# A change to a kernel

A Trainium2 kernel in raw Bass. Each change is traced through the code before it is run; then its result is given, and at the end why.

## The inputs

From the reference program:

~~~python
kernel_name = 'mk_early_fusion_d1_tok_img1024_r4_fcc297'
~~~

The reference program's inputs, by name, type and shape:

~~~text
x: float32 [32, 96, 96, 3]
txt: float32 [32, 77, 256]
L0_tok_W: float32 [256, 768]
L0_tok_b: float32 [256]
L0_attn_Wq: float32 [256, 256]
L0_attn_Wk: float32 [256, 256]
L0_attn_Wv: float32 [256, 256]
L0_attn_Wo: float32 [256, 256]
L0_ffn_phi_w: float32 [2048, 256]
L0_ffn_phi_b: float32 [2048]
L0_ffn_expert_w: float32 [64, 256, 256]
L0_ffn_expert_b: float32 [64, 256]
~~~

## The kernel

This version passes the check below. Parts that the changes do not touch are left out, as marked.

~~~python
import numpy as np
import concourse.bass as bass
from concourse import mybir
from contextlib import ExitStack
F32 = mybir.dt.float32
F32R = mybir.dt.float32r
ALU = mybir.AluOpType
ACT = mybir.ActivationFunctionType
AX_X = mybir.AxisListType.X
BATCH, PATCHES, WORDS, C = 32, 36, 77, 256
T = PATCHES + WORDS
TOKENS = BATCH * T
PDIM = 16 * 16 * 3
KP = PDIM // 128
KC = C // 128
HEADS, DH = 16, 16
EXPERTS, SLOTS = 64, 32
E = EXPERTS * SLOTS
EB = E // 128
# ... lines 20 to 22 left out
GH = 4
GROUPS = HEADS // GH
FULL_TILES = TOKENS // 128
SHORT = TOKENS - FULL_TILES * 128
TILES = FULL_TILES + 1
COMBINE_RING = 4
TG = 4
class Count:
    def __init__(self, k, per, rest):
        self.k, self.per, self.rest = k, per, rest
    def __add__(self, n):
        return Count(self.k, self.per, self.rest + n)
    __radd__ = __add__
    def __sub__(self, n):
        return self + -n
    def __mul__(self, n):
        return Count(self.k, self.per * n, self.rest * n)
    __rmul__ = __mul__
def val(n):
# ... lines 42 to 68 stand in the diff
                if i == 0:
                    sp.dma_start(px[:, 0], patches[0]).then_inc(px_in[0], 16)
# ... lines 71 to 115 stand in the diff
    sem = lambda name: lasting.enter_context(nc.semaphore(f"attend_{name}"))
    h_in = [sb(f"h_in{i}", [T, C]) for i in range(2)]
    h_res = [sb(f"h_res{i}", [T, C]) for i in range(2)]
    h_out = [sb(f"h_out{i}", [T, C]) for i in range(2)]
    cos = sb("cos", [T, DH])
    sin = sb("sin", [T, DH])
    stats, mv, rstd = sb("stats", [T, 6]), sb("mv", [T, 2]), sb("rstd", [T, 1])
    power, eps = sb("power", [T, 1]), sb("eps", [T, 1])
    xn = [sb(f"xn{i}", [T, C]) for i in range(2)]
    xt_hi = [sb(f"xt_hi{i}", [128, KC, T], F32R) for i in range(2)]
    xt_lo = [sb(f"xt_lo{i}", [128, KC, T], F32R) for i in range(2)]
    rope_a, rope_b = sb("rope_a", [T, 2 * HEADS, DH]), sb("rope_b", [T, 2 * HEADS, DH])
    stack = [sb(f"stack{i}", [T, 2, HEADS, 32]) for i in range(2)]
# ... lines 129 to 135 left out
    on = sb("on", [T, GROUPS, GH, DH])
    ont_hi = sb("ont_hi", [128, KC, T], F32R)
    ont_lo = sb("ont_lo", [128, KC, T], F32R)
    phi_hi, phi_lo = phi_parts
    phi_raw, phi_drop = sb("phi_raw", [128, KC, E]), sb("phi_drop", [128, E])
    PIECES = 4
    piece = lambda t, i: t[:].rearrange("p k e -> p (k e)")[:, i * KC * E // PIECES:(i + 1) * KC * E // PIECES]
# ... lines 143 to 153 left out
    tables_in = sem("tables_in")
    phi_in, phi_sub_ok, phi_hi_ok, phi_lo_ok = sem("phi_in"), sem("phi_sub_ok"), sem("phi_hi_ok"), sem("phi_lo_ok")
    h_ld = [sem("h_ld0"), sem("h_ld1")]
    hr_ld = [sem("hr_ld0"), sem("hr_ld1")]
    h2_out = [sem("h2_out0"), sem("h2_out1")]
    consts, values_clear, pads_ok, stack_clear = sem("consts"), sem("values_clear"), sem("pads_ok"), sem("stack_clear")
    stats_ok, mv_ok, xn_ok = sem("stats_ok"), sem("mv_ok"), sem("xn_ok")
    var_ok, rstd_ok = sem("var_ok"), sem("rstd_ok")
    xt_ps_ok, xt_hi_ok, xt_lo_ok = sem("xt_ps_ok"), sem("xt_hi_ok"), sem("xt_lo_ok")
    qk_ok, rope_ok, stack_ok = sem("qk_ok"), sem("rope_ok"), sem("stack_ok")
    q_ps_ok, q_ok, k_ps_ok, k_ok = sem("q_ps_ok"), sem("q_ok"), sem("k_ps_ok"), sem("k_ok")
    v_ps_ok, v_ok = sem("v_ps_ok"), sem("v_ok")
    score_ok, max_ok, qmax_ps_ok, qmax_ok = sem("score_ok"), sem("max_ok"), sem("qmax_ps_ok"), sem("qmax_ok")
    shifted_ok, exp_ok, pv_ok, ot_ok = sem("shifted_ok"), sem("exp_ok"), sem("pv_ok"), sem("ot_ok")
    o_ps_ok, rz_ok, on_ok = sem("o_ps_ok"), sem("rz_ok"), sem("on_ok")
    ont_ps_ok, ont_hi_ok, ont_lo_ok = sem("ont_ps_ok"), sem("ont_hi_ok"), sem("ont_lo_ok")
    wo_ok, h2_ok = sem("wo_ok"), sem("h2_ok")
# ... lines 171 to 180 stand in the diff
                step(Count(k, 2, c), lambda n, c=c: Count(k, 1, (c + n) // 2), c % 2, [True] * 6)
        for b in range(BATCH - 3, BATCH + 2):
            straight(b)
            follow(eng, b)
    def sync(sp, follow):
# ... lines 186 to 195 stand in the diff
        sp.dma_start(phi_raw[112:127, 1], phi[113:128, 1]).then_inc(phi_in, 16)
        sp.dma_start(phi_raw[127:128, 1], slot_bias).then_inc(phi_in, 16)
        def step(b, half, par, flags):
            normalises, projects, turns, scores, finishes, adds = flags
            if normalises and (not isinstance(b, int) or b + 5 < BATCH):
                sp.wait_ge(xn_ok, val(b + 4))
                load(h_in, h_ld, b + 5, 1 - par)
            if adds:
                sp.wait_ge(h2_ok, val(b - 1))
                sp.dma_start(h2[bass.ds(val((b - 2) * T), T), :], h_out[par][:]).then_inc(h2_out[par], 16)
# ... lines 206 to 211 stand in the diff
                step(Count(k, 2, c), None, c % 2, [True] * 6)
        for b in range(BATCH - 5, BATCH + 2):
            step(b, None, b % 2, [0 <= b + n < BATCH for n in (3, 2, 1, 0, -1, -2)])
            follow(sp, b)
    def vector(dve, follow):
        nc.vector.memset(eps[:], EPS)
        nc.vector.memset(power[:], -0.5).then_inc(consts, 1)
        for i in range(2):
            nc.vector.memset(vp[i][:], 0.0).then_inc(values_clear, 1)
        dve.wait_ge(values_clear, 2)
        for i in range(2):
            nc.vector.memset(vp[i][:, :, DH:DH + 1], 1.0).then_inc(pads_ok, 1)
        def step(b, half, par, flags):
# ... lines 225 to 238 left out
            if adds:
                dve.wait_ge(wo_ok, val(b - 1))
                dve.wait_ge(v_ok, val(b + 2) if turns else BATCH)
                dve.wait_ge(hr_ld[par], val(32 * (half(-2) + 1)))
                if not isinstance(b, int) or b >= 4:
                    dve.wait_ge(h2_out[par], val(16 * half(-2)))
                nc.vector.tensor_tensor(h_out[par][:], wo_ps, h_res[par][:], ALU.add).then_inc(h2_ok, 1)
            if normalises:
# ... lines 247 to 252 left out
                nc.vector.tensor_scalar(xn[1 - par][:], h_in[1 - par][:], mv[:, 0:1], rstd[:], ALU.subtract,
                                        ALU.mult).then_inc(xn_ok, 1)
            if projects:
                dve.wait_ge(tables_in, 32)
# ... lines 257 to 259 left out
                nc.vector.tensor_tensor(rope_a[:], qk3, cos[:].unsqueeze(1).broadcast_to([T, 2 * HEADS, DH]),
                                        ALU.mult)
                for e in range(2):
                    last = nc.vector.tensor_tensor(
                        rope_b[:].rearrange("p h (i e) -> p h i e", e=2)[:, :, :, e],
                        qk3.rearrange("p h (i e) -> p h i e", e=2)[:, :, :, 1 - e],
                        sin[:].rearrange("p (i e) -> p i e", e=2)[:, :, e].unsqueeze(1).broadcast_to(
                            [T, 2 * HEADS, DH // 2]), ALU.mult)
                last.then_inc(rope_ok, 1)
            if finishes:
                dve.wait_ge(ont_hi_ok, val(b))
                dve.wait_ge(xt_hi_ok, val(b + 4) if normalises else BATCH)
                nc.vector.tensor_tensor(ont_lo[:], ont_ps, ont_hi[:].bitcast(F32), ALU.subtract).then_inc(ont_lo_ok, 1)
            if normalises:
                dve.wait_ge(xt_hi_ok, val(b + 4))
# ... lines 275 to 281 stand in the diff
        pool.wait_ge(stack_clear, 2)
        for i in range(2):
            nc.gpsimd.memset(stack[i][:, 1, :, DH:DH + 1], 1.0).then_inc(stack_clear, 1)
        pool.wait_ge(consts, 1)
        pool.wait_ge(stack_clear, 4)
        def step(b, half, par, flags):
            normalises, projects, turns, scores, finishes, adds = flags
            if normalises:
                pool.wait_ge(mv_ok, val(b + 4))
                nc.gpsimd.tensor_tensor(mv[:, 1:2], mv[:, 1:2], eps[:], ALU.add).then_inc(var_ok, 1)
                pool.wait_ge(var_ok, val(b + 4))
                nc.gpsimd.tensor_tensor(rstd[:], mv[:, 1:2], power[:], ALU.pow).then_inc(rstd_ok, 1)
            if projects:
                pool.wait_ge(rope_ok, val(b + 3))
                if scores:
                    pool.wait_ge(qmax_ps_ok, val(b + 1))
                by_parity = lambda t: t[:].rearrange("p (a j e) d -> p a j e d", j=GH, e=2)
                for e in range(2):
                    dst = stack[par][:].rearrange("p s h r -> p (s h) r").rearrange(
# ... lines 301 to 318 stand in the diff
            act.wait_ge(shifted_ok, val(b + 1))
            wait_for(act, pv_ok, b)
            part = slice(HALF * i, HALF * (i + 1))
            nc.scalar.activation(prob_t[:, :, part, :], p_score[:, :, HALF * T * i:HALF * T * (i + 1)].rearrange(
                "p j (g t) -> p j g t", t=T), ACT.Exp, scale=DH ** -0.5).then_inc(exp_ok, 1)
        def step(b, half, par, flags):
            normalises, projects, turns, scores, finishes, adds = flags
            if finishes:
                act.wait_ge(pv_ok, val(b))
                wait_for(act, o_ps_ok, b - 1)
                nc.scalar.activation(ot_sb[:], ot_ps, ACT.Copy).then_inc(ot_ok, 1)
            if turns:
                act.wait_ge(q_ps_ok, val(b + 2))
                wait_for(act, score_ok, b)
                nc.scalar.activation(qt[1 - par][:], p_q[:, :, 0:T], ACT.Copy).then_inc(q_ok, 1)
# ... lines 334 to 336 left out
                nc.scalar.activation(vp[1 - par][:, :, 0:DH], v_ps.rearrange("p (h d) -> p h d", d=DH),
                                     ACT.Copy).then_inc(v_ok, 1)
            if scores:
                act.wait_ge(qmax_ps_ok, val(b + 1))
                wait_for(act, shifted_ok, b)
                nc.scalar.activation(qmax[:], p_q[:, :, 0:T], ACT.Copy).then_inc(qmax_ok, 1)
            if turns:
                act.wait_ge(k_ps_ok, val(b + 2))
                wait_for(act, shifted_ok, b)
                nc.scalar.activation(kt[1 - par][:], p_k[:, :, 0:T], ACT.Copy).then_inc(k_ok, 1)
            if scores:
                exp_half(b, 0)
                exp_half(b, 1)
            if finishes:
                act.wait_ge(ont_ps_ok, val(b))
                act.wait_ge(xt_ps_ok, val(b + 4) if normalises else BATCH)
                wait_for(act, wo_ok, b - 1)
                nc.scalar.activation(ont_hi[:], ont_ps, ACT.Copy).then_inc(ont_hi_ok, 1)
            if normalises:
# ... lines 356 to 365 stand in the diff
            for g in range(GROUPS):
                for j in range(GH):
                    rows = slice(32 * j, 32 * j + DH)
                    last = nc.tensor.matmul(p_score[:, j, g * T:(g + 1) * T], qt[par][rows, g, :], kt[par][rows, g, :],
                                            start=True, stop=True)
            last.then_inc(score_ok, 1)
        def shifted_score(par):
            for g in range(GROUPS):
                for j in range(GH):
                    rows = slice(32 * j, 32 * j + DH + 1)
                    last = nc.tensor.matmul(p_score[:, j, g * T:(g + 1) * T], kt[par][rows, g, :], qmax[rows, g, :],
                                            start=True, stop=True)
            last.then_inc(shifted_ok, 1)
        def turn_stack(out, par, s, done):
            for g in range(GROUPS):
                last = nc.tensor.transpose(out[:, g, 0:T], stack[par][:, s, GH * g:GH * (g + 1), :], ident[0:T, 0:T])
            last.then_inc(done, 1)
        def weigh_values(par, g):
            for j in range(GH):
                last = nc.tensor.matmul(ot_ps[32 * j:32 * j + 32, g, :], vp[par][:, head_of(g, j), :],
                                        prob_t[:, j, g, :], start=True, stop=True)
            return last
        def split_product(out, hi, lo, w_hi, w_lo, terms=range(3)):
            for n in terms:
                a, w = ((hi, w_hi), (hi, w_lo), (lo, w_hi))[n]
                for k in range(KC):
                    last = nc.tensor.matmul(out, a[:, k, :], w[:, k, :], start=n == 0 and k == 0,
                                            stop=n == 2 and k == KC - 1)
            return last
        def step(b, half, par, flags):
# ... lines 396 to 401 left out
            if finishes:
                pe.wait_ge(ot_ok, val(b))
                pe.wait_ge(rope_ok, val(b + 2) if turns else BATCH)
                for g in range(GROUPS):
                    last = nc.tensor.transpose(p_qk[:, 128 * g:128 * g + 128], ot_sb[:, g, :], ident[:, :])
                last.then_inc(o_ps_ok, 1)
            if turns:
# ... lines 409 to 411 left out
                pe.wait_ge(xt_lo_ok, val(b + 3) if projects else BATCH)
# ... lines 413 to 417 left out
            if scores:
                pe.wait_ge(max_ok, val(b + 1))
                pe.wait_ge(q_ok, val(b + 2) if turns else BATCH)
# ... lines 421 to 436 left out
            if finishes:
                pe.wait_ge(on_ok, val(b))
                wait_for(pe, h2_ok, b - 1)
                pe.wait_ge(v_ok, val(b + 2) if turns else BATCH)
                for k in range(KC):
                    last = nc.tensor.transpose(ont_ps[:, k, :], on[:].rearrange("p g j d -> p (g j d)")[:, 128 * k:128 * k + 128],
                                               ident[0:T, 0:T])
                last.then_inc(ont_ps_ok, 1)
            if normalises:
                pe.wait_ge(xn_ok, val(b + 4))
                wait_for(pe, h2_ok, b - 1)
                wait_for(pe, v_ok, b + 2)
                for k in range(KC):
                    last = nc.tensor.transpose(xt_ps[:, k, :], xn[1 - par][:, 128 * k:128 * k + 128], ident[0:T, 0:T])
                last.then_inc(xt_ps_ok, 1)
            if scores:
                if turns:
                    pe.wait_ge(k_ok, val(b + 2))
                pe.wait_ge(v_ok, val(b + 1))
                for g in range(GROUPS):
# ... lines 457 to 463 stand in the diff
    phi_lo_ok, pieces = weights_split
    qmax_ok, h2_ok, h2_out = attended
    sb = lambda name, shape, dt=F32: ctx.enter_context(nc.sbuf_tensor(f"slots_{name}", shape, dt))
    pb = lambda name, shape: ctx.enter_context(nc.psum_tensor(f"slots_{name}", shape, F32))
    sem = lambda name: ctx.enter_context(nc.semaphore(f"slots_{name}"))
    RING = 2 * TG
    NB = 4
    XB = EXPERTS // NB
    UNITS = EB // 2
    PER = UNITS // TG
    CT_STORES = 2 * EPB
    LAST = TILES - 1
# ... lines 476 to 478 left out
    with ExitStack() as sums:
        xacc = sums.enter_context(nc.sbuf_tensor("xacc", [128, EB, C], F32))
        eb = sums.enter_context(nc.sbuf_tensor("expert_bias", [128, EB, C], F32))
    y_hi, y_lo = [sb(f"y_{part}", [128, EB, C], F32R) for part in ("hi", "lo")]
    behind = [sb(f"disp{i}", [128, EXPERTS, SLOTS]) for i in range(TG + 1, RING)]
    with ExitStack() as first:
        group = [first.enter_context(nc.sbuf_tensor(f"slots_disp{i}", [128, EXPERTS, SLOTS], F32)) for i in range(TG, 0, -1)]
    hi, lo = [[sb(f"{part}{i}", [128, EB, 128], F32R) for i in range(2)] for part in ("hi", "lo")]
    ct = [sb(f"ct{i}", [128, EB, 128]) for i in range(2)]
    disp = [sb("disp0", [128, EXPERTS, SLOTS]), *group[::-1], *behind]
    h_t = [sb(f"h_t{i}", [128, C]) for i in range(2)]
    xn = [sb(f"xn{i}", [128, C + 1]) for i in range(2)]
    x = [sb(f"x{i}", [128, C]) for i in range(RING)]
# ... lines 492 to 499 left out
    part_sum = [sb(f"part_sum{i}", [128, 2, C]) for i in range(2)]
    logits = pb("logits", [128, EXPERTS, SLOTS])
    p_turn = [pb(f"p_turn{i}", [128, 4, 128]) for i in range(2)]
    p_sum = [pb(f"p_sum{i}", [128, 2, C]) for i in range(2)]
    w = w_slots + [disp[i][:].rearrange("p n s -> p (n s)").rearrange("p (j k c) -> p j k c", j=EPB, k=KC)
                   for i in (5, 6, 7, 0)]
    WRING = len(w)
    xst = [t[:, 0:C].rearrange("p (k c) -> p k c", k=KC) for t in xn]
# ... lines 508 to 510 left out
    p_y = [flat[:, 512 * (2 + i):512 * (2 + i) + C] for i in range(2)]
    as_weights = lambda t: t.rearrange("p (b c) -> p b c", c=128)
    raw = ([as_weights(comb[i][:].rearrange("p s n -> p (s n)")) for i in (1, 0)] + [ct[i][:] for i in (1, 0)])
    h_res = [x[i] for i in (5, 6, 7, 0)]
    o = [sb(f"o{i}", [128, C]) for i in range(2)]
    p_o = [p_turn[i][:].rearrange("p b c -> p (b c)")[:, 0:C] for i in range(2)]
# ... lines 517 to 526 left out
    eb_in, w_in = sem("eb_in"), [sem(f"w_in{i}") for i in range(WRING)]
# ... lines 528 to 533 left out
    static = lambda t: isinstance(t, int)
    rows_of = lambda t: SHORT if static(t) and t == 0 else 128
    first_row = lambda t: 0 if static(t) and t == 0 else t * 128 - (128 - SHORT)
    def wait_for(eng, which, n):
        if not static(n) or n > 0:
            eng.wait_ge(which, val(n))
    def steps(eng, step):
        for t in range(1, TG + 1):
            step(t, lambda n: (t + n) // 2, t)
        with eng.Fori(0, (LAST - TG) // RING - 1) as k:
            for c in range(TG + 1, TG + 1 + RING):
                step(Count(k, RING, c), lambda n, c=c: Count(k, TG, (c + n) // 2), c)
        for t in range(LAST - RING + 1, LAST + 1):
            step(t, lambda n: (t + n) // 2, t)
    def lead(eng, b, begin, step):
        if b == BATCH - 2:
            eng.wait_ge(phi_lo_ok, pieces)
            begin()
        if b >= BATCH - 2 and b <= BATCH:
            t = b - BATCH
            step(t, lambda n: (t + n) // 2, t)
    def turns(eng, step):
        for n in range(COMBINE_RING):
            step(n, 0, n, 128)
        with eng.Fori(0, FULL_TILES // COMBINE_RING - 1) as k:
            for c in range(COMBINE_RING):
                step(Count(k, COMBINE_RING, COMBINE_RING + c), Count(k, 1, 1), c, 128)
        step(FULL_TILES, FULL_TILES // COMBINE_RING, 0, SHORT)
# ... lines 562 to 574 left out
    def sync(sp, attend):
        def load(t, par):
            sp.dma_start(h_t[par][0:rows_of(t)], h2[bass.ds(val(first_row(t)), rows_of(t)), :]).then_inc(h_ld[par], 16)
# ... lines 578 to 590 left out
        def load_expert(i):
            if i >= WRING:
                sp.wait_ge(y_ps_ok, i - WRING + 1)
            sp.dma_start(w[i % WRING], wexp[i]).then_inc(w_in[i % WRING], 16)
        def load_weights(n, c, rows):
            t = 0 if static(n) and n == FULL_TILES else n + 1
            sp.dma_start(raw[c][:, :, 0:rows], ct_dram[bass.ds(val(t * 128), 128), :, 0:rows]).then_inc(w_ld[c], 16)
        def load_residual(n, c, rows):
            t = 0 if static(n) and n == FULL_TILES else n + 1
            sp.dma_start(h_res[c][0:rows], h2[bass.ds(val(first_row(t)), rows), :]).then_inc(res_ld[c], 16)
        def step(t, half, c):
# ... lines 602 to 615 left out
        attend(sp, lambda eng, b: lead(eng, b, begin, step))
        for i in range(2):
            sp.wait_ge(h2_out[i], 16 * (BATCH // 2))
        for j in range(EPB):
            sp.dma_start(eb[SLOTS * j:SLOTS * (j + 1)], ebias[j:j + 1].broadcast_to([SLOTS, EB, C])).then_inc(eb_in, 16)
        steps(sp, step)
# ... lines 622 to 634 left out
        def again(n, turn, c, rows):
# ... lines 636 to 642 left out
    def vector(dve, attend):
        def begin():
            nc.vector.memset(eps[:], EPS)
            nc.vector.memset(e_power[:], -0.5)
            for i in range(2):
                nc.vector.memset(xn[i][:, C:C + 1], 1.0)
# ... lines 649 to 654 left out
        def norm_end(n, par, rows):
# ... lines 656 to 658 left out
            nc.vector.tensor_scalar(xn[par][0:rows, 0:C], h_t[par][0:rows], mv[0:rows, 0:1], rstd[0:rows],
                                    ALU.subtract, ALU.mult).then_inc(x_ok, 1)
        def keep_sum(s, u):
            part = xacc[:, 2 * u:2 * u + 2, :]
            dve.wait_ge(sum_ok, val(s + 1))
            if s == 0:
                for i in range(2):
                    dve.wait_ge(h2_out[i], 16 * (BATCH // 2))
            if s < UNITS:
                nc.vector.tensor_copy(part, p_sum[u % 2][:]).then_inc(acc_ok, 1)
            else:
                dve.wait_ge(acc_ok, s)
                dve.wait_ge(add_ok, s - UNITS + 1)
                nc.vector.tensor_tensor(part, p_sum[u % 2][:], part, ALU.add).then_inc(acc_ok, 1)
# ... lines 673 to 678 left out
        def step(t, half, c):
            live, nxt, ahead = flags(t)
            rows, nrows = rows_of(t), rows_of(t + 1)
            def dispatch_in(b):
# ... lines 683 to 687 left out
                nc.vector.tensor_tensor(disp[c % RING][0:rows, bank(b), :], logits[0:rows, bank(b), :],
                                        dmax[0:rows, bank(b)].unsqueeze(2).broadcast_to([rows, XB, SLOTS]),
                                        ALU.subtract).then_inc(dsub_ok, 1)
# ... lines 691 to 695 left out
            if nxt:
                dve.wait_ge(xt_hi_ok, val(t + 2))
                nc.vector.tensor_tensor(xt_lo[:, :, 0:nrows], p_turn[0][:, 0:KC, 0:nrows],
                                        xt_hi[:, :, 0:nrows].bitcast(F32), ALU.subtract).then_inc(xt_lo_ok, 1)
# ... lines 700 to 729 left out
        attend(dve, lambda eng, b: lead(eng, b, begin, step))
        steps(dve, step)
        combine_sum(LAST, LAST, 128)
        def gather(u):
# ... lines 734 to 737 left out
            nc.vector.tensor_tensor(part, p_sum[u % 2][:], part, ALU.add).then_inc(last_ok, 1)
# ... lines 739 to 746 left out
        def scale(u):
            dve.wait_ge(e_rstd_ok, u + 1)
            for i in range(2 * u, 2 * u + 2):
                nc.vector.tensor_scalar(xacc[:, i], xacc[:, i], e_mv[:, i, 0:1], e_rstd[:, i:i + 1], ALU.subtract,
                                        ALU.mult).then_inc(norm_ok, 1)
        def add_bias(i):
            dve.wait_ge(y_ps_ok, i + 1)
            wait_for(dve, y_lo_ok, i - 1)
            nc.vector.tensor_tensor(y[i % 2], p_y[i % 2], eb[:, i], ALU.add).then_inc(y_ok, 1)
# ... lines 756 to 764 left out
        def finish(n, turn, c, rows):
            dve.wait_ge(mm_ok, val(n + 1))
            dve.wait_ge(res_ld[c], val(16 * (turn + 1)))
            if not static(n) or n >= 2:
                dve.wait_ge(st[c % 2], val(16 * (2 * turn + c // 2)))
            nc.vector.tensor_tensor(o[c % 2][0:rows], p_o[c % 2][0:rows], h_res[c][0:rows], ALU.add).then_inc(o_ok, 1)
        def low_weights(n, c, rows):
            dve.wait_ge(hi_ok, val(n + 1))
            wait_for(dve, mm_ok, n - 1)
            nc.vector.tensor_tensor(lo[c % 2][:, :, 0:rows], raw[c][:, :, 0:rows], hi[c % 2][:, :, 0:rows].bitcast(F32),
                                    ALU.subtract).then_inc(lo_ok, 1)
# ... lines 776 to 780 left out
        def low_part(n, turn, c, rows):
            if not static(n) or n >= 2:
                low_weights(n, c, rows)
            if not static(n) or n >= 1:
                finish(n - 1, turn if c else turn - 1, (c - 1) % COMBINE_RING, 128)
        turns(dve, low_part)
        finish(FULL_TILES, FULL_TILES // COMBINE_RING, 0, SHORT)
    def gpsimd(pool, attend):
# ... lines 789 to 791 left out
        def add_sum(s, u):
# ... lines 793 to 795 left out
            nc.gpsimd.tensor_tensor(part, part, part_sum[u % 2][:], ALU.add).then_inc(add_ok, 1)
        def step(t, half, c):
# ... lines 798 to 800 left out
            if ahead:
                arows = rows_of(t + 2)
                pool.wait_ge(mv_ok, val(t + 3))
                nc.gpsimd.tensor_tensor(mv[0:arows, 1:2], mv[0:arows, 1:2], eps[0:arows], ALU.add).then_inc(var_ok, 1)
# ... lines 805 to 808 left out
            last = static(t) and t == LAST
            if last:
# ... lines 811 to 815 left out
            if live:
                pool.wait_ge(cmax_ok, val(t + 1))
                for i in range(2):
                    m = comb[c % 2][0:rows, shalf(i), :]
                    nc.gpsimd.tensor_tensor(m, m, cmax[0:rows, shalf(i)].unsqueeze(2).broadcast_to([rows, SLOTS // 2, EXPERTS]),
                                            ALU.subtract).then_inc(csub_ok, 1)
                if not last:
# ... lines 823 to 832 left out
        attend(pool, lambda eng, b: lead(eng, b, begin, step))
        steps(pool, step)
        def deviation(u):
            part = slice(2 * u, 2 * u + 2)
            pool.wait_ge(e_mv_ok, 2 * u + 2)
            nc.gpsimd.tensor_scalar(e_mv[:, part, 1], e_mv[:, part, 1], EPS, None, ALU.add).then_inc(e_var_ok, 1)
            pool.wait_ge(e_var_ok, u + 1)
            nc.gpsimd.tensor_tensor(e_rstd[:, part], e_mv[:, part, 1], e_power[:, part], ALU.pow).then_inc(e_rstd_ok, 1)
        def low_part(i):
            pool.wait_ge(y_hi_ok, i + 1)
            nc.gpsimd.tensor_tensor(y_lo[:, i], y[i % 2], y_hi[:, i].bitcast(F32), ALU.subtract).then_inc(y_lo_ok, 1)
# ... lines 844 to 850 left out
        def send(n, turn, c, rows):
# ... lines 852 to 857 left out
    def scalar(act, attend):
        def keep_quarter(t, par, half, q):
# ... lines 860 to 862 left out
            nc.scalar.activation(ct[par][:, 4 * q:4 * q + 4, 0:rows_of(t)], p_turn[q % 2][:, :, 0:rows_of(t)],
                                 ACT.Copy).then_inc(ct_ok, 1)
        def keep_sum(s, u):
# ... lines 866 to 868 left out
            nc.scalar.activation(part_sum[u % 2][:], p_sum[u % 2][:], ACT.Copy).then_inc(acc_ok, 1)
        def step(t, half, c):
# ... lines 871 to 878 left out
            if live:
# ... lines 880 to 882 left out
                nc.scalar.activation(x[c % RING][0:rows], xn[c % 2][0:rows, 0:C], ACT.Copy).then_inc(kept_ok, 1)
            if nxt:
                act.wait_ge(xt_ps_ok, val(t + 2))
                nc.scalar.activation(xt_hi[:, :, 0:nrows], p_turn[0][:, 0:KC, 0:nrows], ACT.Copy).then_inc(xt_hi_ok, 1)
            if live:
                wait_for(act, ct_ps_ok, 4 * (t - 1))
                for b in range(NB):
                    act.wait_ge(dsub_ok, val(NB * t + b + 1))
                    nc.scalar.activation(comb[c % 2][0:rows, :, bank(b)],
                                         logits[0:rows, bank(b), :].rearrange("p n s -> p s n"), ACT.Copy).then_inc(copied_ok, 1)
# ... lines 893 to 910 left out
        attend(act, lambda eng, b: lead(eng, b, lambda: None, step))
        steps(act, step)
# ... lines 913 to 916 left out
        def keep_turned(i):
            act.wait_ge(t_ps_ok, i + 1)
            wait_for(act, y_ps_ok, i - 1)
            nc.scalar.activation(xst[i % 2], p_t[i % 2], ACT.Copy).then_inc(t_ok, 1)
        def high_part(i):
            act.wait_ge(y_ok, i + 1)
            nc.scalar.activation(y_hi[:, i], y[i % 2], ACT.Copy).then_inc(y_hi_ok, 1)
        def high_weights(n, turn, c, rows):
            act.wait_ge(w_ld[c], val(16 * (turn + 1)))
# ... lines 926 to 928 left out
            nc.scalar.activation(hi[c % 2][:, :, 0:rows], raw[c][:, :, 0:rows], ACT.Copy).then_inc(hi_ok, 1)
# ... lines 930 to 949 left out
        def later_weights(n, turn, c, rows):
            if not static(n) or n >= 2:
                high_weights(n, turn, c, rows)
        turns(act, later_weights)
    def tensor(pe, attend):
        def turn_x(t, c, nrows):
            pe.wait_ge(x_ok, val(t + 2))
            if static(t) and t == -1:
                pe.wait_ge(qmax_ok, BATCH)
            wait_for(pe, ct_ok, 4 * (t - 2) + 3)
            for k in range(KC):
                last = nc.tensor.transpose(p_turn[0][:, k, 0:nrows], xn[(c + 1) % 2][0:nrows, 129 * k:129 * k + 128],
                                           ident[0:nrows, 0:nrows])
            last.then_inc(xt_ps_ok, 1)
        def turn_weights(t, c, q):
# ... lines 965 to 970 left out
            for i in range(4):
                e = 4 * q + i
                last = nc.tensor.transpose(p_turn[q % 2][:, i, 0:rows], weights[:, 128 * e:128 * e + 128],
                                           ident[0:rows, 0:rows])
            last.then_inc(ct_ps_ok, 1)
        def add_products(u, tiles, newest):
            for i in range(2):
                e = 2 * u + i
                for n, (d, rows) in enumerate(tiles):
                    if i == 0 and n == len(tiles) - 1:
                        pe.wait_ge(disp_ok, val(newest))
                    last = nc.tensor.matmul(p_sum[u % 2][:, i, :],
                                            disp[d][0:rows].rearrange("p n s -> p (n s)")[:, 128 * e:128 * e + 128],
                                            x[d][0:rows], start=n == 0, stop=n == len(tiles) - 1)
            return last
        def multiply_group(t, c):
            for s, u in sums(t, c):
                group = (c - 1) // TG
                tiles = [(0, SHORT)] if c <= TG else [(d % RING, 128) for d in range(TG * group - TG + 1, TG * group + 1)]
# ... lines 990 to 994 left out
                add_products(u, tiles, done).then_inc(sum_ok, 1)
        def multiply_logits(t, nrows, banks):
            pe.wait_ge(xt_lo_ok, val(t + 2))
            for b in banks:
# ... lines 999 to 1002 left out
                for i, (a, wt) in enumerate(((xt_hi, phi_hi), (xt_hi, phi_lo), (xt_lo, phi_hi))):
                    for k in range(KC):
                        last = nc.tensor.matmul(out_b, a[:, k, 0:nrows], wt[:, k, cols], start=i == 0 and k == 0,
                                                stop=i == 2 and k == KC - 1)
                last.then_inc(logit_ok, 1)
        def step(t, half, c):
# ... lines 1009 to 1026 left out
        attend(pe, lambda eng, b: lead(eng, b, lambda: None, step))
        pe.wait_ge(h2_ok, BATCH)
        steps(pe, step)
# ... lines 1030 to 1037 left out
        def turn(i):
# ... lines 1039 to 1042 left out
            for k in range(KC):
                last = nc.tensor.transpose(p_t[i % 2][:, k], xacc[:, i, 128 * k:128 * k + 128], ident[:, :])
            last.then_inc(t_ps_ok, 1)
        def apply(i):
            pe.wait_ge(t_ok, i + 1)
            pe.wait_ge(w_in[i % WRING], 16 * (i // WRING + 1))
            wait_for(pe, y_ok, i - 1)
            for k in range(KC):
                for j in range(EPB):
                    last = nc.tensor.matmul(p_y[i % 2][SLOTS * j:SLOTS * (j + 1), :],
                                            xst[i % 2][:, k, SLOTS * j:SLOTS * (j + 1)],
                                            w[i % WRING][:, j, k, :], start=k == 0, stop=k == KC - 1)
            last.then_inc(y_ps_ok, 1)
# ... lines 1056 to 1064 left out
        turn(0)
        turn(1)
        for i in range(EB):
# ... lines 1068 to 1070 left out
            if i + 2 < EB:
                turn(i + 2)
        def combine(n, turn_, c, rows):
# ... lines 1074 to 1078 left out
            for a, part, ready in ((hi, y_hi, y_hi_ok), (hi, y_lo, y_lo_ok), (lo, y_hi, y_hi_ok)):
                for e in range(EB):
                    if static(n) and n == 0:
                        pe.wait_ge(ready, e + 1)
                    last = nc.tensor.matmul(p_o[c % 2][0:rows], a[c % 2][:, e, 0:rows], part[:, e, :],
                                            start=k == 0, stop=k == 3 * EB - 1)
                    k += 1
            last.then_inc(mm_ok, 1)
        turns(pe, combine)
    return sync, vector, gpsimd, scalar, tensor
def program(nc, patches, txt, wt, tok_b, wqk, wv, wo, phi, phi_b, wexp, ebias, rope_cos, rope_sin, identity, out):
    emb = nc.dram_tensor("emb", (BATCH * PATCHES, C), F32, kind="Internal").ap()
    h2 = nc.dram_tensor("h2", (TOKENS, C), F32, kind="Internal").ap()
    ct = nc.dram_tensor("combine_t", (TILES * 128, EB, 128), F32, kind="Internal").ap()
    def parts(ctx, name, shape):
        return [ctx.enter_context(nc.sbuf_tensor(f"{name}_{part}", shape, F32R)) for part in ("hi", "lo")]
    with (nc.sbuf_tensor("ident", [128, 128], F32) as ident, ExitStack() as whole):
        with ExitStack() as shared:
            phi_parts = parts(shared, "phi", [128, KC, E])
        w_slots = [whole.enter_context(nc.sbuf_tensor(f"expert_w{i}", [128, EPB, KC, C], F32))[:] for i in range(2 * KC)]
        with ExitStack() as first:
# ... lines 1100 to 1108 stand in the diff
            s_sync, s_vector, s_gpsimd, s_scalar, s_tensor = routed
            @block.sync
            def _(sp):
                s_sync(sp, a_sync)
            @block.vector
            def _(dve):
                s_vector(dve, a_vector)
            @block.gpsimd
            def _(pool):
                s_gpsimd(pool, a_gpsimd)
            @block.scalar
            def _(act):
                s_scalar(act, a_scalar)
            @block.tensor
            def _(pe):
                s_tensor(pe, a_tensor)
def kernel(x, txt, L0_tok_W, L0_tok_b, L0_attn_Wq, L0_attn_Wk, L0_attn_Wv, L0_attn_Wo, L0_ffn_phi_w, L0_ffn_phi_b,
# ... lines 1126 to 1129 left out
    x, txt = np.asarray(x), np.asarray(txt)
    patches = x.reshape(BATCH, 6, 16, 6, 16, 3).transpose(0, 1, 3, 2, 4, 5).reshape(-1, 128, KP, 128).transpose(0, 3, 2, 1)
    def lead(w, k):
        w = np.asarray(w)
        return w.reshape(w.shape[0], k, 128).transpose(2, 1, 0)
    order = [head_of(g, j) for g in range(GROUPS) for j in range(GH)]
    wo = np.asarray(L0_attn_Wo).reshape(C, HEADS, DH)[:, order, :].reshape(C, C)
    wexp = np.asarray(L0_ffn_expert_w).reshape(EB, EPB, KC, 128, C).transpose(0, 3, 1, 2, 4)
    ebias = np.asarray(L0_ffn_expert_b).reshape(EB, EPB, C).transpose(1, 0, 2)
    inv = 1.0 / 10000.0 ** (np.arange(0, DH, 2, dtype=np.float32) / DH)
    freqs = np.arange(T, dtype=np.float32)[:, None] * inv[None, :]
    cos = np.repeat(np.cos(freqs), 2, axis=1).astype(np.float32)
    sin = np.stack([-np.sin(freqs), np.sin(freqs)], axis=-1).reshape(T, DH).astype(np.float32)
    arrays = {
        "patches": a(patches), "txt": a(txt.reshape(BATCH * WORDS, C)), "wt": a(lead(L0_tok_W, KP)),
        "tok_b": a(np.asarray(L0_tok_b).reshape(1, C)),
        "wqk": a(lead(np.concatenate([np.asarray(L0_attn_Wq), np.asarray(L0_attn_Wk)]), KC)),
        "wv": a(lead(L0_attn_Wv, KC)), "wo": a(lead(wo, KC)), "phi": a(lead(L0_ffn_phi_w, KC)),
        "phi_b": a(np.asarray(L0_ffn_phi_b).reshape(1, E)), "wexp": a(wexp), "ebias": a(ebias),
        "rope_cos": cos, "rope_sin": sin, "identity": np.eye(128, dtype=np.float32),
    }
    nc = bacc.Bacc("TRN2", target_bir_lowering=False, num_devices=1)
    args = {n: nc.dram_tensor(n, v.shape, mybir.dt.from_np(v.dtype), kind="ExternalInput").ap() for n, v in arrays.items()}
    out = nc.dram_tensor("out", (TOKENS, C), F32, kind="ExternalOutput").ap()
    program(nc, out=out, **args)
    r = run_bass_kernel_spmd(nc, [arrays], core_ids=[0])
    return r.results[0]["out"].reshape(BATCH, T, C)
~~~

## The check

Each version is built for the chip and then run in the instruction-level simulator with its race detector on. The run must end, and the outputs must be finite and agree with the reference within bounds. A version can fail by a data race, a semaphore race, a deadlock, NaN or inf, wrong values, a read of memory that it has not written, or a refusal by the build. The simulator fills memory that was never written with NaN and refuses most reads of bytes that still belong to an earlier tile.

## Change 1, to the kernel above

~~~diff
--- before.py
+++ after.py
@@ -42,27 +42,28 @@
     return n if isinstance(n, int) else n.k * n.per + n.rest
 def head_of(g, j):
     return 8 * (g // 2) + 2 * j + g % 2
-def embed(nc, patches, wt, bias_row, emb, loads, identity, ident):
+def embed(nc, ctx, lasting, patches, wt, bias_row, emb, loads, identity, ident):
     tiles = BATCH * PATCHES // 128
     BANKS = 4
-    with ExitStack() as ctx:
-        sb = lambda name, shape, dt=F32: ctx.enter_context(nc.sbuf_tensor(f"embed_{name}", shape, dt))
-        sem = lambda name: ctx.enter_context(nc.semaphore(f"embed_{name}"))
-        px = sb("px", [128, tiles, KP, 128])
-        wt_sb = sb("wt_sb", [128, KP, C])
-        bias = sb("tok_bias", [128, C])
-        emb_sb = sb("emb_sb", [128, tiles, C])
-        raw = [sb(f"raw{n}", list(hi.shape)) for n, (_, hi, _) in enumerate(loads)]
-        acc = [ctx.enter_context(nc.psum_tensor(f"embed_acc{i}", [128, C], F32)) for i in range(BANKS)]
-        px_in = [sem(f"px_in{t}") for t in range(tiles)]
-        w_in, b_in = [sem("tok_w_in0"), sem("tok_w_in1")], sem("tok_b_in")
-        ident_in = sem("ident_in")
-        raw_in = [sem(f"raw_in{n}") for n in range(len(loads))]
-        hi_done, lo_done = sem("hi_done"), sem("lo_done")
-        mm_done, emb_ready, emb_out = sem("emb_mm"), sem("emb_ready"), sem("emb_out")
-        block = ctx.enter_context(nc.Block())
-        @block.sync
-        def _(sp):
+    turn = {-4: range(0, 1), -3: range(1, 3), -2: range(3, 5), -1: range(5, 7), 0: range(7, tiles)}
+    sb = lambda name, shape, dt=F32: ctx.enter_context(nc.sbuf_tensor(f"embed_{name}", shape, dt))
+    sem = lambda name: lasting.enter_context(nc.semaphore(f"embed_{name}"))
+    px = sb("px", [128, tiles, KP, 128])
+    wt_sb = sb("wt_sb", [128, KP, C])
+    bias = sb("tok_bias", [128, C])
+    emb_sb = sb("emb_sb", [128, tiles, C])
+    raw = [sb(f"raw{n}", list(hi.shape)) for n, (_, hi, _) in enumerate(loads)]
+    with ExitStack() as banks:
+        acc = [banks.enter_context(nc.psum_tensor(f"embed_acc{i}", [128, 512], F32)) for i in range(BANKS)]
+    px_in = [sem(f"px_in{t}") for t in range(tiles)]
+    w_in, b_in = [sem("tok_w_in0"), sem("tok_w_in1")], sem("tok_b_in")
+    ident_in = sem("ident_in")
+    raw_in = [sem(f"raw_in{n}") for n in range(len(loads))]
+    hi_done, lo_done = sem("hi_done"), sem("lo_done")
+    mm_done, emb_ready = sem("emb_mm"), sem("emb_ready")
+    emb_out = [sem("emb_out0"), sem("emb_out1"), sem("emb_out2")]
+    def sync(sp, b):
+        if b == -4:
             for i in range(2):
                 part = slice(i * KP // 2, (i + 1) * KP // 2)
                 sp.dma_start(wt_sb[:, part], wt[:, part]).then_inc(w_in[i], 16)
@@ -71,45 +72,51 @@
             sp.dma_start(bias[:], bias_row.broadcast_to([128, C])).then_inc(b_in, 16)
             for t in range(1, tiles):
                 sp.dma_start(px[:, t], patches[t]).then_inc(px_in[t], 16)
-            for t in range(tiles):
-                sp.wait_ge(emb_ready, t + 1)
-                sp.dma_start(emb[t * 128:(t + 1) * 128, :], emb_sb[:, t]).then_inc(emb_out, 16)
-            sp.wait_ge(emb_out, 16 * tiles)
-            sp.wait_ge(ident_in, 16)
-        @block.scalar
-        def _(act):
-            act.wait_ge(px_in[tiles - 2], 16)
-            act.dma_start(ident[:], identity).then_inc(ident_in, 16)
-            for n, (src, _, _) in enumerate(loads):
-                act.dma_start(raw[n][:], src).then_inc(raw_in[n], 16)
-            for n, (_, hi, _) in enumerate(loads):
-                act.wait_ge(raw_in[n], 16)
-                nc.scalar.activation(hi[:], raw[n][:], ACT.Copy).then_inc(hi_done, 1)
-        @block.gpsimd
-        def _(pool):
-            for n, (_, hi, lo) in enumerate(loads):
-                pool.wait_ge(hi_done, n + 1)
-                nc.gpsimd.tensor_tensor(lo[:], raw[n][:], hi[:].bitcast(F32), ALU.subtract).then_inc(lo_done, 1)
-            pool.wait_ge(lo_done, len(loads))
-        @block.tensor
-        def _(pe):
-            for t in range(tiles):
-                pe.wait_ge(px_in[t], 16)
-                if t >= BANKS:
-                    pe.wait_ge(emb_ready, t - BANKS + 1)
-                for k in range(KP):
-                    if t == 0 and k % (KP // 2) == 0:
-                        pe.wait_ge(w_in[k // (KP // 2)], 16)
-                    last = nc.tensor.matmul(acc[t % BANKS][:], px[:, t, k, :], wt_sb[:, k, :],
-                                            start=k == 0, stop=k == KP - 1)
-                last.then_inc(mm_done, 1)
-        @block.vector
-        def _(dve):
+        for t in turn[b]:
+            sp.wait_ge(emb_ready, t + 1)
+            sp.dma_start(emb[t * 128:(t + 1) * 128, :], emb_sb[:, t]).then_inc(emb_out[min(t, 2)], 16)
+    def scalar(act, b):
+        if b > -4:
+            return
+        act.wait_ge(px_in[tiles // 2], 16)
+        act.dma_start(ident[:], identity).then_inc(ident_in, 16)
+        for n, (src, _, _) in enumerate(loads):
+            act.dma_start(raw[n][:], src).then_inc(raw_in[n], 16)
+        for n, (_, hi, _) in enumerate(loads):
+            act.wait_ge(raw_in[n], 16)
+            nc.scalar.activation(hi[:], raw[n][:], ACT.Copy).then_inc(hi_done, 1)
+    def gpsimd(pool, b):
+        if b > -4:
+            return
+        for n, (_, hi, lo) in enumerate(loads):
+            pool.wait_ge(hi_done, n + 1)
+            nc.gpsimd.tensor_tensor(lo[:], raw[n][:], hi[:].bitcast(F32), ALU.subtract).then_inc(lo_done, 1)
+    def tensor(pe, b):
+        for t in turn[b]:
+            pe.wait_ge(px_in[t], 16)
+            if t >= BANKS:
+                pe.wait_ge(emb_ready, t - BANKS + 1)
+            for k in range(KP):
+                if t == 0 and k % (KP // 2) == 0:
+                    pe.wait_ge(w_in[k // (KP // 2)], 16)
+                last = nc.tensor.matmul(acc[t % BANKS][:, 0:C], px[:, t, k, :], wt_sb[:, k, :],
+                                        start=k == 0, stop=k == KP - 1)
+            last.then_inc(mm_done, 1)
+        if b == -3:
+            pe.wait_ge(ident_in, 16)
+        if b == -2:
+            pe.wait_ge(lo_done, len(loads))
+        if b == 0:
+            pe.wait_ge(emb_ready, tiles)
+    def vector(dve, b):
+        if b == -4:
             dve.wait_ge(b_in, 16)
-            for t in range(tiles):
-                dve.wait_ge(mm_done, t + 1)
-                nc.vector.tensor_tensor(emb_sb[:, t], acc[t % BANKS][:], bias[:], ALU.add).then_inc(emb_ready, 1)
-def attend(nc, ctx, lasting, emb, txt, rope_cos, rope_sin, ident, wqk, wv, wo, phi, slot_bias, phi_parts, h2):
+        for t in turn[b]:
+            dve.wait_ge(mm_done, t + 1)
+            nc.vector.tensor_tensor(emb_sb[:, t], acc[t % BANKS][:, 0:C], bias[:], ALU.add).then_inc(emb_ready, 1)
+    return (sync, vector, gpsimd, scalar, tensor), emb_out
+def attend(nc, ctx, lasting, embedded, emb_out, emb, txt, rope_cos, rope_sin, ident, wqk, wv, wo, phi, slot_bias, phi_parts, h2):
+    e_sync, e_vector, e_gpsimd, e_scalar, e_tensor = embedded
     (wqk_hi, wqk_lo), (wv_hi, wv_lo), (wo_hi, wo_lo) = wqk, wv, wo
     sb = lambda name, shape, dt=F32: ctx.enter_context(nc.sbuf_tensor(f"attend_{name}", shape, dt))
     pb = lambda name, shape: ctx.enter_context(nc.psum_tensor(f"attend_{name}", shape, F32))
@@ -171,10 +178,12 @@
     def wait_for(eng, which, n):
         if not isinstance(n, int) or n > 0:
             eng.wait_ge(which, val(n))
-    def steps(eng, step, follow):
+    def steps(eng, step, enter, follow):
         def straight(b):
             step(b, lambda n: (b + n) // 2, b % 2, [0 <= b + n < BATCH for n in (3, 2, 1, 0, -1, -2)])
         for b in range(-3, 3):
+            if b <= 0:
+                enter(eng, b)
             straight(b)
         with eng.Fori(0, (BATCH - 6) // 2) as k:
             for c in (3, 4):
@@ -186,10 +195,12 @@
         def load(dst, ld, b, par):
             sp.dma_start(dst[par][0:PATCHES, :], emb[bass.ds(val(b * PATCHES), PATCHES), :]).then_inc(ld[par], 16)
             sp.dma_start(dst[par][PATCHES:T, :], txt[bass.ds(val(b * WORDS), WORDS), :]).then_inc(ld[par], 16)
+        e_sync(sp, -4)
+        sp.dma_start(cos[:], rope_cos).then_inc(tables_in, 16)
+        sp.dma_start(sin[:], rope_sin).then_inc(tables_in, 16)
+        sp.wait_ge(emb_out[0], 16)
         for b in range(2):
             load(h_in, h_ld, b, b)
-        sp.dma_start(cos[:], rope_cos).then_inc(tables_in, 16)
-        sp.dma_start(sin[:], rope_sin).then_inc(tables_in, 16)
         sp.dma_start(phi_drop[:], phi[0:1, 1].broadcast_to([128, E])).then_inc(phi_in, 16)
         sp.dma_start(phi_raw[:, 0], phi[:, 0]).then_inc(phi_in, 16)
         sp.dma_start(phi_raw[0:112, 1], phi[1:113, 1]).then_inc(phi_in, 16)
@@ -206,6 +217,12 @@
             if scores:
                 load(h_res, hr_ld, b, par)
         for b in range(-3, 3):
+            if b <= 0:
+                e_sync(sp, b)
+            if b == -2:
+                sp.wait_ge(emb_out[1], 16)
+            if b == 0:
+                sp.wait_ge(emb_out[2], 16 * (BATCH * PATCHES // 128 - 2))
             step(b, None, b % 2, [0 <= b + n < BATCH for n in (3, 2, 1, 0, -1, -2)])
         with sp.Fori(0, (BATCH - 8) // 2) as k:
             for c in (3, 4):
@@ -275,7 +292,8 @@
                 nc.vector.tensor_tensor(xt_lo[1 - par][:], xt_ps, xt_hi[1 - par][:].bitcast(F32),
                                         ALU.subtract).then_inc(xt_lo_ok, 1)
         dve.wait_ge(stack_clear, 4)
-        steps(dve, step, follow)
+        e_vector(dve, -4)
+        steps(dve, step, e_vector, follow)
     def gpsimd(pool, follow):
         for i in range(2):
             nc.gpsimd.memset(stack[i][:], 0.0).then_inc(stack_clear, 1)
@@ -301,18 +319,20 @@
                         "p (a e j) r -> p a e j r", e=2, j=GH)[:, :, e, :, 0:DH]
                     nc.gpsimd.tensor_tensor(dst, by_parity(rope_a)[:, :, :, e], by_parity(rope_b)[:, :, :, e],
                                             ALU.add).then_inc(stack_ok, 1)
-            if isinstance(b, int) and -2 <= b < PIECES - 2:
+            if isinstance(b, int) and -1 <= b < PIECES - 1:
                 pool.wait_ge(phi_in, 80)
-                i = b + 2
+                i = b + 1
                 rows = slice(0, 128 if i < PIECES // KC else 127)
                 part = slice(i * KC * E // PIECES % E, i * KC * E // PIECES % E + KC * E // PIECES)
                 nc.gpsimd.tensor_tensor(piece(phi_raw, i)[rows], piece(phi_raw, i)[rows], phi_drop[rows, part],
                                         ALU.subtract).then_inc(phi_sub_ok, 1)
-            if isinstance(b, int) and -1 <= b < PIECES - 1:
-                pool.wait_ge(phi_hi_ok, b + 2)
-                nc.gpsimd.tensor_tensor(piece(phi_lo, b + 1), piece(phi_raw, b + 1), piece(phi_hi, b + 1).bitcast(F32),
+            if isinstance(b, int) and (0 <= b < PIECES - 1 or b == BATCH - 3):
+                i = min(b, PIECES - 1)
+                pool.wait_ge(phi_hi_ok, i + 1)
+                nc.gpsimd.tensor_tensor(piece(phi_lo, i), piece(phi_raw, i), piece(phi_hi, i).bitcast(F32),
                                         ALU.subtract).then_inc(phi_lo_ok, 1)
-        steps(pool, step, follow)
+        e_gpsimd(pool, -4)
+        steps(pool, step, e_gpsimd, follow)
     def scalar(act, follow):
         act.wait_ge(pads_ok, 2)
         def exp_half(b, i):
@@ -356,10 +376,12 @@
                 act.wait_ge(xt_ps_ok, val(b + 4))
                 wait_for(act, v_ps_ok, b + 2)
                 nc.scalar.activation(xt_hi[1 - par][:], xt_ps, ACT.Copy).then_inc(xt_hi_ok, 1)
-            if isinstance(b, int) and -1 <= b < PIECES - 1:
-                act.wait_ge(phi_sub_ok, b + 2)
-                nc.scalar.activation(piece(phi_hi, b + 1), piece(phi_raw, b + 1), ACT.Copy).then_inc(phi_hi_ok, 1)
-        steps(act, step, follow)
+            if isinstance(b, int) and (0 <= b < PIECES - 1 or b == BATCH - 3):
+                i = min(b, PIECES - 1)
+                act.wait_ge(phi_sub_ok, i + 1)
+                nc.scalar.activation(piece(phi_hi, i), piece(phi_raw, i), ACT.Copy).then_inc(phi_hi_ok, 1)
+        e_scalar(act, -4)
+        steps(act, step, e_scalar, follow)
     def tensor(pe, follow):
         pe.wait_ge(pads_ok, 2)
         def score(par):
@@ -457,7 +479,8 @@
                     pe.wait_ge(exp_ok, val(2 * b + g // HALF + 1))
                     last = weigh_values(par, g)
                 last.then_inc(pv_ok, 1)
-        steps(pe, step, follow)
+        e_tensor(pe, -4)
+        steps(pe, step, e_tensor, follow)
     return (sync, vector, gpsimd, scalar, tensor), (phi_lo_ok, PIECES), (qmax_ok, h2_ok, h2_out)
 def slots(nc, ctx, h2, phi, ident, ct_dram, ebias, wexp, w_slots, out, weights_split, attended):
     phi_hi, phi_lo = phi
@@ -1100,9 +1123,10 @@
             wqk_parts = parts(first, "wqk", [128, KC, 2 * C])
             wv_parts = parts(first, "wv", [128, KC, C])
             wo_parts = parts(first, "wo", [128, KC, C])
-            embed(nc, patches, wt, tok_b, emb, [(wqk, *wqk_parts), (wv, *wv_parts), (wo, *wo_parts)], identity, ident)
-            attended, weights_split, ends = attend(nc, first, whole, emb, txt, rope_cos, rope_sin, ident, wqk_parts, wv_parts,
-                                                   wo_parts, phi, phi_b, phi_parts, h2)
+            embedded, emb_out = embed(nc, first, whole, patches, wt, tok_b, emb,
+                                      [(wqk, *wqk_parts), (wv, *wv_parts), (wo, *wo_parts)], identity, ident)
+            attended, weights_split, ends = attend(nc, first, whole, embedded, emb_out, emb, txt, rope_cos, rope_sin, ident,
+                                                   wqk_parts, wv_parts, wo_parts, phi, phi_b, phi_parts, h2)
         routed = slots(nc, whole, h2, phi_parts, ident, ct, ebias, wexp, w_slots, out, weights_split, ends)
         with nc.Block() as block:
             a_sync, a_vector, a_gpsimd, a_scalar, a_tensor = attended
~~~

### Trace

**Step 1. The diff in order.**
- `embed` takes `ctx, lasting`. Its SBUF tensors go into `ctx`, its semaphores into `lasting`, and its four `acc` tensors into a private stack that closes at once. Its block becomes five functions over `turn`.
- `emb_out` becomes three semaphores.
- `attend` receives the functions. `steps` calls `enter` for b <= 0.
- `sync` reorders the table loads and adds waits on `emb_out`.
- `gpsimd` and `scalar` move the phi pieces: the subtraction to b = -1..2, the high and low parts to b = 0..2 and b = 29.
- `program` passes `first` as `ctx` and `whole` as `lasting`.

**Step 2. Embedding order on each engine.** The turns are tile 0; 1,2; 3,4; 5,6; 7,8.
- PE first waits `pads_ok` 2, which needs only DVE memsets. DVE's `stack_clear` 4 needs Pool, and Pool needs `consts`, raised earlier by DVE.
- At -4, PE uses `px_in[0]` and both `w_in`, giving `mm_done` 1. DVE then gives `emb_ready` 1, SP stores tile 0 and loads h_in.
- At -3, PE multiplies tiles 1 and 2 before its transposes, DVE adds them, and SP waits `emb_ready` 2 and 3.
- Tile 4 reuses bank 0 under `emb_ready` 1. Tile 8 needs `emb_ready` 5, raised at -2.
- ACT needs `pads_ok` 2, `px_in[4]` and the raw loads only. Pool's `hi_done` waits are met by ACT.

No cycle appears.

**Step 3. Which rows of `emb` are stored before each load?**
- `load(h_in, ...)` for batches 0, 1 and 2 reads rows 0 to 107, all in tile 0, behind `emb_out[0]` 16.
- Step -2 loads batch 3, rows 108 to 143, behind `emb_out[1]`.
- Batches 4, 5 and 6 end at row 251, inside tile 1.
- Batch 7 starts at row 252 and reaches tile 2. Step 0 has by then waited `emb_out[2]` for 16*(9-2) = 112, the full total of seven stores, so sharing that semaphore leaves no intermediate value to misread.

The loads are ordered.

**Step 4. Weights and identity.** PE waits `ident_in` at -3, before the first transpose. It waits `lo_done` 3 at -2, before the first split product, and the low parts follow `hi_done`, so the high parts are covered as well. The removed SP and Pool waits are replaced by these.

**Step 5. PSUM reuse.** The `acc` tensors are whole banks, 512 fp32 each, and attend's tensors may take the same four. `p_score` is indexed with four groups of bank size and is first written at b = 0. The preceding `pe.wait_ge(emb_ready, tiles)` closes that pair. The declarations of attend's PSUM tensors are left out, so which tensor sits in banks 0 to 3 is not visible. Nothing printed contradicts `p_score` being there.

**Step 6. Phi pieces.**
- Pool subtracts pieces 0..3 at b = -1..2 after `phi_in` 80, which is five DMAs.
- ACT at b = 0, 1, 2 waits `phi_sub_ok` 1, 2, 3. At b = 29, `min(29, 3)` = 3 gives piece 3 and a wait for 4.
- Pool waits `phi_hi_ok` 1..4. `straight` covers 29 as an integer, and the loop's `Count` values are not integers.
- `phi_lo_ok` reaches 4 at b = 29, one step before `lead` asks for it at 30.

The counts agree.

**Step 7. SBUF addresses after the move.** `first` closes before `slots` allocates, so slots' tensors reuse its range. Offsets below are in bytes per partition from the end of `w_slots`, taking scope-ordered allocation.

For `first`:
- The weight parts take 16384.
- Embed takes px 27648, wt_sb 6144, bias 1024, emb_sb 9216 and raw 8192, together 52224.
- Attend now starts at 68608 instead of 16384.
- Attend's printed tensors through `stack` add 24268, reaching 92876.
- Uses imply two qt (3616), two kt (3616), qmax 1808, prob_t 7232, two vp (4096) and ot_sb 1808, together 22176. Their declarations are left out.
- `on` therefore begins near 115052 and ends near 116076. ont_hi ends near 116980 and ont_lo near 117884. phi_raw and phi_drop follow, to about 142500.

Adding `w_slots` and ident gives about 176000, below the usable 208 KiB that the Trainium skill's SBUF page gives. Phi's parts share the range of `w_slots`. Space is no obstacle.

**Step 8. Slots' early tensors against those addresses.**
- xacc and eb take 32768, `behind` 24576 (to 57344), the group with hi and lo over it 32768 (to 90112), ct 16384 (to 106496), and disp0 8192 (to 114688).
- h_t then takes 114688..116736, slots' xn to 118792, and x to 126984.

Before the change attend ended near 90300, so h_t and xn lay clear above it. Now h_t and xn lie over on, ont_hi and ont_lo.

**Step 9. Does a wait separate the two users?** `lead` at b = BATCH - 2 does `eng.wait_ge(phi_lo_ok, pieces)` and then `begin()`. That wait protects phi_raw and phi_drop, and nothing else in attend. DVE's `begin` executes `nc.vector.memset(xn[i][:, C:C + 1], 1.0)`; for i = 0 that is byte 117760, inside the estimated ont_lo. SP's `sp.dma_start(h_t[par]...)` fills bytes that belong to `on` and ont_hi. Attend still has steps 31 and 32: `finishes` is true while b-1 < 32, so DVE writes ont_lo, ACT writes ont_hi, and PE transposes `on`. `phi_lo_ok` says nothing about those accesses. Could `h2_out` protect them? It is waited only after `attend(sp, ...)` and in `keep_sum`, both later than `lead`. The unseen waits of slots' step may order some loads, but the printed memset comes after only the phi wait and DVE's own program order, which does not hold PE's reads.

**Step 10. Later overlaps.** disp0 covers 106496..114688, the region of prob_t and its neighbours. It is written at t = 0 after PE's logits, which follow PE's attend step 31, the last that reads `prob_t`, so queue order and `logit_ok` close that pair. Embed's px and emb_sb lie under later tensors, and their users finished long before.

**Step 11. Weighing.** Embedding order, phi counts and `emb` rows close. The exposed place is the 52224-byte shift of attend's buffers under slots' early h_t and xn, guarded only by `phi_lo_ok`. The overlap is about 3 KiB and rests on two inferences: the left-out attend declarations, and no large allocation in the short left-out passage before `xacc`. The forecast is an unordered SBUF access during the lead-in at b = 30, with wrong values or a read of the wrong tile's data as later consequences.

Verdict before the run: it fails with a data race (chance of passing: 42 in 100).

### Result

The version failed with a data race.

~~~text
RaceCondition: Single-core race (core 0)
WRITE(slots_h_t0) without proper synchronization with prior op READ(attend_on) which is PE instruction #2707, but this WRITE is only synchronized with PE instructions through #2682. The current op is SDMA packets on HWDGE queue of SP (qSPDynamicHW) engines 0,1,2,3,4,5,6,7,8,9,10,11,12,13,14,15 (#183 on engine 0).
Prior Instruction I-5366 :  PE Matmult wait:S[attend_v_ok]>=32 out=[dt.float32@attend_p_row_set+256:[[512, 128], [1, 113]]] in=[dt.float32@ident_set:[[128, 113], [1, 113]], dt.float32@attend_on_set:[[256, 113], [1, 128]]] start_tensor_calc=True stop_tensor_calc=True is_transpose=True tile_size=(128, 128) tile_position=(0, 0) 
Current Instruction I-238 :  SP DMACopy wait:S[attend_h2_out1]>=32 out=[dt.float32@slots_h_t0_set:[[256, 32], [1, 256]]] in=[dt.float32@h2_set:[[256, 32], [1, 256]]] queue=qSPDynamicHW mode=Copy oob_is_err=True cce_op=AluOpType.bypass single_packet=False ant_dge_precooked=True  update:S[slots_h_ld0]+=16
~~~

## Trying a fix

Step 9's fault: the SP load of 32 rows into slots_h_t0, waiting only for attend_h2_out1 >= 32, overwrites attend_on, which PE #2707 reads; SP is ordered only through #2682. Allocating embed's tensors behind attend's removes Step 7's 52224-byte shift and keeps the lead-in.

~~~diff
--- before.py
+++ after.py
@@ -49,9 +49,12 @@
     sb = lambda name, shape, dt=F32: ctx.enter_context(nc.sbuf_tensor(f"embed_{name}", shape, dt))
     sem = lambda name: lasting.enter_context(nc.semaphore(f"embed_{name}"))
-    px = sb("px", [128, tiles, KP, 128])
-    wt_sb = sb("wt_sb", [128, KP, C])
-    bias = sb("tok_bias", [128, C])
-    emb_sb = sb("emb_sb", [128, tiles, C])
-    raw = [sb(f"raw{n}", list(hi.shape)) for n, (_, hi, _) in enumerate(loads)]
+    px = wt_sb = bias = emb_sb = raw = None
+    def place():
+        nonlocal px, wt_sb, bias, emb_sb, raw
+        px = sb("px", [128, tiles, KP, 128])
+        wt_sb = sb("wt_sb", [128, KP, C])
+        bias = sb("tok_bias", [128, C])
+        emb_sb = sb("emb_sb", [128, tiles, C])
+        raw = [sb(f"raw{n}", list(hi.shape)) for n, (_, hi, _) in enumerate(loads)]
     with ExitStack() as banks:
         acc = [banks.enter_context(nc.psum_tensor(f"embed_acc{i}", [128, 512], F32)) for i in range(BANKS)]
@@ -115,5 +118,5 @@
             dve.wait_ge(mm_done, t + 1)
             nc.vector.tensor_tensor(emb_sb[:, t], acc[t % BANKS][:, 0:C], bias[:], ALU.add).then_inc(emb_ready, 1)
-    return (sync, vector, gpsimd, scalar, tensor), emb_out
+    return (sync, vector, gpsimd, scalar, tensor), emb_out, place
 def attend(nc, ctx, lasting, embedded, emb_out, emb, txt, rope_cos, rope_sin, ident, wqk, wv, wo, phi, slot_bias, phi_parts, h2):
     e_sync, e_vector, e_gpsimd, e_scalar, e_tensor = embedded
@@ -1124,8 +1127,9 @@
             wv_parts = parts(first, "wv", [128, KC, C])
             wo_parts = parts(first, "wo", [128, KC, C])
-            embedded, emb_out = embed(nc, first, whole, patches, wt, tok_b, emb,
+            embedded, emb_out, place = embed(nc, first, whole, patches, wt, tok_b, emb,
                                       [(wqk, *wqk_parts), (wv, *wv_parts), (wo, *wo_parts)], identity, ident)
             attended, weights_split, ends = attend(nc, first, whole, embedded, emb_out, emb, txt, rope_cos, rope_sin, ident,
                                                    wqk_parts, wv_parts, wo_parts, phi, phi_b, phi_parts, h2)
+            place()
         routed = slots(nc, whole, h2, phi_parts, ident, ct, ebias, wexp, w_slots, out, weights_split, ends)
         with nc.Block() as block:
~~~

Attend's buffers return to their passing addresses, likely below h_t and xn. Embed's tensors now lie under slots' early ones, but their users end at b = 0: SP has waited emb_ready 9 and every emb_out total, and phi_lo_ok 4 covers the raw readers. The SBUF total is unchanged, and acc keeps its banks because it is still allocated first. The remaining risk is a later fault that the race hid, or an embed access not ordered transitively. Chance of passing: 85 in 100.

The patched version passed the check.

The run confirms the placement cure in the simulator; the patched version was not run on a chip. No wait is added, and the embedding still overlaps attention. "waiting only for attend_h2_out1 >= 32" is too narrow: SP had also passed `phi_lo_ok` in `lead` and `h2_ok` in its own steps. The byte offsets remain estimates that rest on left-out lines.

## Why change 1 failed

The deciding rule comes from the message and the code: a write to reused SBUF bytes must be ordered after the old reads and writes of them, here PE's read. In the passing kernel placement protected them, not a semaphore, because embed's own stack closed before attend allocated.

A chip could be harmed too. The Trainium skill's SBUF page gives DMA and engines separate ports, which order nothing, so the load can overwrite `on` before PE reads it.

The trace in hindsight. The forecast was right. Steps 8 and 9 decided it: the size 52224 recounts from printed lines, 115052 and 114688 remain estimates that rest on left-out lines, and step 9 names the reported pair, an SP load into `h_t` over `on`, beside its memset example.

Step 9 is false in "It is waited only after `attend(sp, ...)` and in `keep_sum`". The reported load itself waits `attend_h2_out1` at 32, while the later wait is for 256. Attend's own DVE step also waits on `h2_out[par]` before it writes `h_out`. The load's smaller wait did not cover PE's read. Step 9 is also too narrow in "nothing else in attend": the fourth `phi_lo_ok` follows ACT's wait for `ont_ps_ok` 29 at b = 29, so it also covers PE's transposes of `on` through that step, but not the later one that was reported.

Step 7 guessed the left-out attend declarations. The first run settles that `on` and `h_t0` overlap, but not the exact addresses, and the memset pair in step 9 was not reported. The patched version passes with embed's tensors allocated behind attend's, which fits the shift that step 7 found. Its pass also fits the PSUM order that step 5 argued, but does not show its bank guess. It does not test step 10's order of `disp0` over `prob_t`: by the trace's estimates the patch moves attend's buffers out from under `disp0`.

To carry over. When a change keeps earlier buffers allocated below a later phase's buffers, recompute where that phase now lies against tensors that reuse the range. For each new overlap, check that the later phase's writes to those bytes are ordered after every read and write of the old buffer there.
